# A change to a kernel

A Trainium2 kernel in raw Bass. Each change is traced through the code before it is run; then its result is given, and at the end why.

## The inputs

The reference program's inputs, by name, type and shape:

~~~text
x: float32 [16, 112, 112, 96]
L0_conv_qkv_w: float32 [96, 288]
L0_conv_qkv_b: float32 [288]
L0_conv_proj_w: float32 [96, 96]
L0_conv_proj_b: float32 [96]
L0_conv_rel_bias: float32 [169, 3]
L0_conv_ln1_g: float32 [96]
L0_conv_ln1_b: float32 [96]
L0_conv_ln2_g: float32 [96]
L0_conv_ln2_b: float32 [96]
L0_conv_fc1_w: float32 [96, 384]
L0_conv_fc1_b: float32 [384]
L0_conv_fc2_w: float32 [384, 96]
L0_conv_fc2_b: float32 [96]
L1_conv_dw_kernel: float32 [3, 3, 1, 96]
L1_conv_dw_bias: float32 [96]
L1_conv_pw_kernel: float32 [1, 1, 96, 96]
L1_conv_pw_bias: float32 [96]
L1_conv_gamma: float32 [96]
L1_conv_beta: float32 [96]
L1_conv_moving_mean: float32 [96]
L1_conv_moving_var: float32 [96]
~~~

## The kernel

This version passes the check below. Parts that the changes do not touch are left out, as marked.

~~~python
from contextlib import ExitStack
import numpy as np
import concourse.bass as bass
from concourse import mybir
ALU = mybir.AluOpType
ACT = mybir.ActivationFunctionType
F32 = mybir.dt.float32
AX_X = mybir.AxisListType.X
WS, SHIFT = 7, 3
NT = WS * WS
HW, C, HEADS = 112, 96, 3
HD = C // HEADS
NWIN = HW // WS
TOK = WS * HW
PT_ = WS * NWIN
HALF = TOK // 2
HID = 4 * C
MC = HID // 128
PAIRS = NWIN // 2
PAIR = 64 + NT
SLOTS = HEADS * PAIRS
QUADS = PAIRS // 2
HALVES = ((0, 4), (4, 3))
SCALE = float(HD) ** -0.5
PACKED = ((("q", 1), ("q", 2), ("q", 0), ("k", 0)), (("q", 0), ("k", 0), ("q", 1), ("q", 2)))
HEAD_OF = ((1, 0), (2, 2), (0, 1))
ROWS_OF = ((0, 0), (1, 3), (2, 2))
APART = 2
LN_EPS, BN_EPS = 1e-4, 1e-3
MASKED = -100.0
MAP_W = HW + 2
AREA = 10
AREAS = 6
TOP_ROWS, LOW_ROWS = 5, 2
ACT_NORM = HALVES[0][1]
BIAS_LOADS = NT + 1
UNROLL = 4
def swin_conv_kernel(nc, x, qkv_w, qkv_b, proj_w, proj_b, rel_bias_rt, ln1_g, ln1_b, ln2_g, ln2_b,
                     fc1_w, fc1_b, fc2_w, fc2_b, dw_kernel, dw_bias, pw_kernel, pw_bias, gamma, beta,
                     moving_mean, moving_var, eye, rolled_eye, mask, head_blocks, out):
    B = x.shape[0]
    NS = B * NWIN
    x_chunks = x.rearrange("b h (c j) f -> (b h c) (j f)", j=WS)
    out_rows = out.rearrange("b h w f -> (b h) w f")
    def nth(strip, tiles, tile):
        if strip > NS - 1:
            return tiles * NS
        return tiles * strip + tile + 1
    def wait(eng, sem, count):
        if count <= 0:
            return
        eng.wait_ge(sem, count)
    def has(strip):
        return 0 <= strip < NS
    def steps(eng, step, first=-2):
        for t in range(first, NS + 4):
            step(t, t % UNROLL)
    def area_of_strip(s):
        image, k = divmod(s, NWIN)
        if k == 0:
            return (4 + image % 2) * AREA
        return (3 if k == NWIN - 1 else k % 3) * AREA
    def area_below_strip(s):
        image, k = divmod(s, NWIN)
        return area_of_strip(image * NWIN + (k + 1) % NWIN)
    with ExitStack() as ctx:
        def sb(name, *shape):
            return ctx.enter_context(nc.sbuf_tensor(name, list(shape), F32))
        def sem(name):
            return ctx.enter_context(nc.semaphore(name))
        ident = sb("ident", 128, 128)
        roll = sb("roll", PT_, PT_)
# ... lines 73 to 77 left out
        w1 = sb("w1", C, HID)
        w2 = sb("w2", 128, MC, C)
        wpw = sb("wpw", C + 1, C)
# ... lines 81 to 86 left out
        table_load = sb("table_load", 1, 2)
        x_in = sb("x_in", PT_, 4, WS, C)
        xn = sb("xn", PT_, WS, C)
        x1 = sb("x1", PT_, WS, C)
        x1n = sb("x1n", PT_, WS, C)
# ... lines 92 to 98 left out
        probT = sb("probT", PAIR, HEADS, QUADS, PAIR)
        attnT = sb("attnT", C + 1, NT, NWIN)
        x1T = sb("x1T", C, TOK)
        hT = sb("hT", 128, MC, TOK)
        acc = sb("acc", C + 1, 2, WS, HW)
# ... lines 104 to 111 left out
        bank = [ctx.enter_context(nc.psum_tensor(f"bank{i}", [128, 512], F32)) for i in range(8)]
# ... lines 113 to 116 left out
        x_loaded = [sem(f"x_loaded{i}") for i in range(4)]
        out_stored = [sem(f"out_stored{i}") for i in range(2)]
        xt_psum, q_psum, k_psum, v_psum = sem("xt_psum"), sem("q_psum"), sem("k_psum"), sem("v_psum")
        s_psum, pt_psum, o_psum, proj_psum = sem("s_psum"), sem("pt_psum"), sem("o_psum"), sem("proj_psum")
        x1t_psum, h_psum, y_psum = sem("x1t_psum"), sem("h_psum"), sem("y_psum")
        pw_psum = sem("pw_psum")
        xt_ready, q_ready, k_copied, exp_done = sem("xt_ready"), sem("q_ready"), sem("k_copied"), sem("exp_done")
        k0_moved, half_scored = sem("k0_moved"), sem("half_scored")
        pt_ready, o_ready, x1t_ready = sem("pt_ready"), sem("o_ready"), sem("x1t_ready")
        h_ready, ymap_ready, out_ready = sem("h_ready"), sem("ymap_ready"), sem("out_ready")
        xn_ready, x1n_ready = sem("xn_ready"), sem("x1n_ready")
        s_biased, max_ready, sum_done, rec_ready = sem("s_biased"), sem("max_ready"), sem("sum_done"), sem("rec_ready")
        v_ready, x1_ready = sem("v_ready"), sem("x1_ready")
# ... lines 130 to 137 left out
        xn_rest, x1n_rest = sem("xn_rest"), sem("x1n_rest")
# ... lines 139 to 144 left out
        rows = x1[0:1].rearrange("p j f -> p (j f)")
# ... lines 146 to 153 left out
        def _(sp):
# ... lines 155 to 170 left out
            for dst, src in ((proj_b_row, proj_b), (pw_b_row, pw_bias), (beta_row, beta),
                             (mean_row, moving_mean)):
                sp.dma_start(dst, src.rearrange("(u f) -> u f", u=1)).then_inc(rows_loaded, 16)
            def load(t, phase):
                s = t + 3
                if not has(s):
                    return
                slot = (phase + 3) % UNROLL
                wait(sp, x1_ready, nth(t - 1, 2, 1))
                image, k = s // NWIN, s % NWIN
                first = (image * HW + k * WS + SHIFT) * NWIN
                wrapped = (image * HW + (k + 1) % NWIN * WS) * NWIN
                top = (WS - SHIFT) * NWIN
                dst = x_in[:, slot].rearrange("p j f -> p (j f)")
                sp.dma_start(dst[0:top], x_chunks[first:first + top]).then_inc(x_loaded[slot], 16)
                sp.dma_start(dst[top:PT_], x_chunks[wrapped:wrapped + PT_ - top]).then_inc(x_loaded[slot], 16)
# ... lines 187 to 198 left out
            def move_keys(t):
                if not has(t + 1):
                    return
                for u, (a, b) in enumerate(((96, 64), (32, 0))):
                    wait(sp, q_ready, nth(t + 1, 2, u))
                    sp.dma_start(k0[b:b + HD, :], qk[a:a + HD, u * HALF:(u + 1) * HALF]).then_inc(k0_moved, 16)
            def step(t, phase):
                load(t, phase)
                move_keys(t)
                store(t, phase)
            load(-3, 1)
            load(-2, 2)
            sp.wait_ge(dve_set, 6)
            sp.dma_start(wproj[C:C + 1], proj_row).then_inc(row_moved, 16)
            sp.wait_ge(dve_set, 11)
            sp.dma_start(wpw[C:C + 1], pw_row).then_inc(row_moved, 16)
            sp.wait_ge(pool_cleared, 1)
# ... lines 216 to 229 left out
        def _(pe):
# ... lines 231 to 252 left out
            def scores(t):
                if not has(t):
                    return
                wait(pe, q_ready, nth(t, 2, 1))
                wait(pe, k_copied, nth(t, 1, 0))
                wait(pe, k0_moved, 32 * (t + 1))
                wait(pe, pt_ready, nth(t - 1, 3, 0))
                wait(pe, ymap_ready, nth(t - 2, 2, 0))
                wait(pe, out_ready, nth(t - 5, 2, 1))
# ... lines 262 to 289 left out
            def queries_keys(t):
                if not has(t + 1):
                    return
                wait(pe, xt_ready, nth(t + 1, 2, 1))
                for u in range(2):
                    pe.matmul(bank[3 + u][:, 0:HALF], wqk[:, u, :], xT[:, u * HALF:(u + 1) * HALF],
                              start=True, stop=True).then_inc(q_psum, 1)
                wait(pe, x1_ready, nth(t - 1, 2, 0))
                for u in range(2):
                    mm = pe.matmul(bank[5][64 * u:64 * u + 64, 0:HALF], wk12[:], xT[:, u * HALF:(u + 1) * HALF],
                                   start=True, stop=True)
                mm.then_inc(k_psum, 1)
            def values(t, i):
                if not has(t + 1):
                    return
                if i == 0:
                    wait(pe, ymap_ready, nth(t - 2, 2, 1))
                else:
                    wait(pe, q_ready, nth(t + 1, 2, 0))
                for q in range(2 * i, 2 * i + 2):
                    for side in range(2):
                        for odd in range(2):
                            w = 4 * q + 2 * odd + side
                            at = (2 * (q % 2) + side) * C
                            mm = pe.matmul(bank[(7, 3)[i]][64 * odd:64 * odd + NT, at:at + C],
                                           xT[:, w * NT:(w + 1) * NT], wv[:], start=True, stop=True)
                mm.then_inc(v_psum, 1)
            def turn_x1(t):
                if not has(t - 1):
                    return
                wait(pe, x1n_rest, nth(t - 1, 1, 0))
                for i, (js, b) in enumerate(((range(4, 7), 0), (range(0, 4), 1))):
                    if i == 1:
                        wait(pe, x1n_ready, nth(t - 1, 1, 0))
                    wait(pe, s_biased, nth(t, 3, i))
                    if not has(t):
                        wait(pe, (pt_ready, ymap_ready)[i], (nth(t - 1, 3, 0), nth(t - 2, 2, 0))[i])
                    for a, j in enumerate(js):
                        mm = pe.transpose(bank[b][0:C, a * PT_:(a + 1) * PT_], x1n[:, j, :], ident[0:PT_, 0:PT_])
                    mm.then_inc(x1t_psum, 1)
            def hidden(t, half):
                if not has(t - 1):
                    return
                for i in range(MC * half, MC * (half + 1)):
                    m = i % MC
                    first, n = ((0, 4), (4, 3))[half]
                    if m == 0:
                        wait(pe, x1t_ready, nth(t - 1, 2, 1 - half))
                    if i == 0:
                        wait(pe, k_copied, nth(t + 1, 1, 0))
                    elif i == 1:
                        wait(pe, x1_ready, nth(t - 1, 2, 1))
                    elif i == 2:
                        wait(pe, x1t_ready, nth(t - 1, 2, 0))
                    else:
                        wait(pe, h_ready, nth(t - 1, 6, i - 3))
                    pe.matmul(bank[(5, 6, 0)[m]][:, 0:n * PT_], w1[:, m * 128:(m + 1) * 128],
                              x1T[:, first * PT_:(first + n) * PT_], start=True, stop=True).then_inc(h_psum, 1)
            def second_layer(t, half):
                if not has(t - 1):
                    return
                first, n = ((0, 4), (4, 3))[half]
                b = (1, 7)[half]
                if half == 0:
                    wait(pe, x1t_ready, nth(t - 1, 2, 1))
                    wait(pe, x1_ready, nth(t - 1, 2, 1))
                else:
                    wait(pe, v_ready, nth(t + 1, 2, 0))
                    wait(pe, ymap_ready, nth(t - 2, 2, 1))
                for a in range(n):
                    pe.matmul(bank[b][0:C, a * PT_:(a + 1) * PT_], x1[:, first + a, :], ident[0:PT_, 0:PT_],
                              is_transpose=True, start=(a == 0), stop=False)
                for m in range(MC):
                    wait(pe, h_ready, nth(t - 1, 6, 3 * half + m))
                    mm = pe.matmul(bank[b][0:C, 0:n * PT_], w2[:, m, :], hT[:, m, first * PT_:(first + n) * PT_],
                                   start=False, stop=(m == MC - 1))
                mm.then_inc(y_psum, 1)
            prob_flat = prob[0:PAIR].rearrange("p a m -> p (a m)")
            def turn_probs(t, h):
                wait(pe, p_ready, nth(t, 3, h))
                if h == 0:
                    wait(pe, h_ready, nth(t - 1, 6, 5))
                elif h == 1:
                    wait(pe, v_ready, nth(t + 1, 2, 1))
                else:
                    wait(pe, out_ready, nth(t - 4, 2, 0))
                    wait(pe, q_ready, nth(t + 1, 2, 1))
                for q in range(QUADS):
                    mm = pe.transpose(bank[(0, 3, 4)[h]][0:PAIR, q * PAIR:(q + 1) * PAIR],
                                      prob_flat[:, (h * PAIRS + 2 * q) * 64:][:, 0:PAIR],
                                      ident[0:PAIR, 0:PAIR])
                mm.then_inc(pt_psum, 1)
            def weigh_values(t, phase, g):
                if g == 0:
                    wait(pe, v_ready, nth(t, 2, 1))
                    wait(pe, h_ready, nth(t - 1, 6, 4))
                wait(pe, pt_ready, nth(t, 3, g))
                for q in range(QUADS):
                    for side in range(2):
                        for odd in range(2):
                            rows = slice(64 * odd, 64 * odd + NT)
                            at = (2 * q + side) * NT
                            h = HEAD_OF[g][q // 2]
                            mm = pe.matmul(bank[5 + odd][h * HD:(h + 1) * HD, at:at + NT],
                                           vw[rows, phase % 2, q, side, h * HD:(h + 1) * HD],
                                           probT[rows, g, q, 64 * side:64 * side + NT], start=True, stop=True)
                if g == HEADS - 1:
                    mm.then_inc(o_psum, 1)
            def turn_x(t):
                if not has(t + 2):
                    return
                wait(pe, xn_ready, nth(t + 2, 1, 0))
                wait(pe, xn_rest, nth(t + 2, 1, 0))
                for i, (js, perm, b) in enumerate(((range(3, 7), ident[0:PT_, 0:PT_], 3), (range(0, 3), roll[:], 4))):
                    wait(pe, pt_ready, nth(t, 3, i + 1))
                    wait(pe, q_ready, nth(t + 1, 2, i))
                    wait(pe, v_ready, nth(t + 1, 2, 1))
                    wait(pe, out_ready, nth(t - 4, 2, 0))
                    for a, j in enumerate(js):
                        mm = pe.transpose(bank[b][0:C, a * PT_:(a + 1) * PT_], xn[:, j, :], perm)
                    mm.then_inc(xt_psum, 1)
            def pointwise(t, phase, i):
                if not has(t - 4):
                    return
                first, n = HALVES[i]
                if not has(t):
                    wait(pe, out_ready, nth(t - 5, 2, i))
                if i == 0:
                    wait(pe, tap_done, nth(t - 4, 9, 8))
                    wait(pe, q_ready, nth(t + 1, 2, 1))
                else:
                    wait(pe, s_biased, nth(t, 3, 2))
                for a in range(n):
                    mm = pe.matmul(bank[(4, 2)[i]][0:HW, a * C:(a + 1) * C], acc[:, phase % 2, first + a, :], wpw[:],
                                   start=True, stop=True)
                mm.then_inc(pw_psum, 1)
            def project(t):
                if not has(t):
                    return
                wait(pe, o_ready, nth(t, 1, 0))
                for i, (first, n, b) in enumerate(((0, 4, 5), (4, 3, 6))):
                    for a in range(n):
                        j = first + a
                        col = j - SHIFT if j >= SHIFT else j - SHIFT + WS
                        mm = pe.matmul(bank[b][0:PT_, a * C:(a + 1) * C],
                                       attnT[:, col * WS:(col + 1) * WS, :], wproj[:],
                                       start=True, stop=True)
                    mm.then_inc(proj_psum, 1)
            def step(t, phase):
                scores(t)
                queries_keys(t)
                values(t, 0)
                values(t, 1)
                turn_x1(t)
                pointwise(t, phase, 0)
                hidden(t, 0)
                hidden(t, 1)
                second_layer(t, 0)
                second_layer(t, 1)
                if has(t):
                    for h in range(HEADS):
                        turn_probs(t, h)
                    for h in range(HEADS):
                        weigh_values(t, phase, h)
                turn_x(t)
                pointwise(t, phase, 1)
                project(t)
            steps(pe, step)
        @block.scalar
        def _(act):
# ... lines 460 to 462 left out
            def exps(t, g):
                if not has(t):
                    return
                wait(act, shifted, nth(t, 3, g))
                p = prob[:, g * PAIRS:(g + 1) * PAIRS, 0:NT]
                act.activation(p, p, ACT.Exp).then_inc(exp_done, 1)
# ... lines 469 to 476 left out
            def keys(t):
                if not has(t + 1):
                    return
                wait(act, s_psum, nth(t, 1, 0))
                wait(act, k_psum, nth(t + 1, 1, 0))
                act.activation(k12[:], bank[5][:, 0:HALF], ACT.Identity, bias=bqkv[:, 2:3]).then_inc(k_copied, 1)
            def outputs(t, phase, i):
                if not has(t - 4):
                    return
                slot = phase % 2
                first, n = HALVES[i]
                if i == 0:
                    wait(act, out_stored[slot], 32 * ((t - 4) // 2))
                wait(act, pw_psum, nth(t - 4, 2, i))
                act.copy(o_tile[:, slot, first:first + n],
                         bank[(4, 2)[i]][0:HW, 0:n * C].rearrange("p (r f) -> p r f", r=n)).then_inc(out_ready, 1)
            def normalise(which, s, dst, src, ready):
                b = ln[which]
                wait(act, scale_ready[which], nth(s, 1, 0))
                for j in range(ACT_NORM):
                    last = act.activation(dst[:, j], src[:, j], ACT.Identity, bias=b["offset"][:, j:j + 1],
                                          scale=b["rstd"][:, j:j + 1])
                last.then_inc(ready, 1)
            def x1_turned(t):
                if not has(t - 1):
                    return
                wait(act, h_psum, nth(t - 2, 6, 5))
                for i, (first, n, b) in enumerate(((4, 3, 0), (0, 4, 1))):
                    wait(act, x1t_psum, nth(t - 1, 2, i))
                    act.copy(x1T[:, first * PT_:(first + n) * PT_], bank[b][0:C, 0:n * PT_]).then_inc(x1t_ready, 1)
            def gelus(t):
                if not has(t - 1):
                    return
                wait(act, y_psum, nth(t - 2, 2, 1))
                for i in range(2 * MC):
                    half, m = i // MC, i % MC
                    first, n = ((0, 4), (4, 3))[half]
                    wait(act, h_psum, nth(t - 1, 6, i))
                    act.activation(hT[:, m, first * PT_:(first + n) * PT_], bank[(5, 6, 0)[m]][:, 0:n * PT_],
                                   ACT.Gelu_apprx_tanh, bias=bfc1[:, m:m + 1]).then_inc(h_ready, 1)
            def probs_turned(t, h):
                if not has(t):
                    return
                wait(act, o_psum, nth(t - 1, 1, 0))
                wait(act, pt_psum, nth(t, 3, h))
                act.copy(probT[:, h].rearrange("p q n -> p (q n)"), bank[(0, 3, 4)[h]][0:PAIR, 0:QUADS * PAIR])\
                    .then_inc(pt_ready, 1)
            def attention_out(t):
                if not has(t):
                    return
                wait(act, proj_psum, nth(t - 1, 2, 1))
                wait(act, o_psum, nth(t, 1, 0))
                far = (WS - SHIFT) * WS
                slots = attnT[0:C].rearrange("p n (q o s) -> p o q s n", q=QUADS, o=2)
                outs = [bank[5 + odd][0:C, 0:PAIRS * NT].rearrange("p (q s n) -> p q s n", q=QUADS, s=2)
                        for odd in range(2)]
                for odd in range(2):
                    act.copy(slots[:, odd, :, :, 0:far], outs[odd][:, :, :, 0:far])
                shifted_slots = attnT[0:C].rearrange("p n (q k) -> p q k n", q=QUADS)
                act.copy(shifted_slots[:, :, 1:3, far:], outs[0][:, :, :, far:])
                act.copy(shifted_slots[:, :, 3, far:], outs[1][:, :, 0, far:])
                act.copy(shifted_slots[:, 1:QUADS, 0, far:], outs[1][:, 0:QUADS - 1, 1, far:])
                act.copy(shifted_slots[:, 0, 0, far:], outs[1][:, QUADS - 1, 1, far:]).then_inc(o_ready, 1)
            def x_turned(t, i):
                if not has(t + 2):
                    return
                first, n, b = ((0, 4, 3), (4, 3, 4))[i]
                wait(act, v_psum, nth(t + 1, 2, 1))
                wait(act, xt_psum, nth(t + 2, 2, i))
                src = bank[b][0:C, 0:n * PT_].rearrange("p (n w) -> p n w", w=NWIN)
                dst = xT[:].rearrange("p (w n) -> p n w", w=NWIN)[:, first * WS:(first + n) * WS, :]
                act.copy(dst, src).then_inc(xt_ready, 1)
            def into_map(t, half):
                if not has(t - 1):
                    return
                s = t - 1
                first, n = ((0, 4), (4, 3))[half]
                if half == 0:
                    wait(act, tap_done, nth(t - 4, 9, 8))
                area = area_of_strip(s)
                if s % NWIN == NWIN - 1:
                    parts = [(0, 4, area + 2), (4, 3, area + 7)]
                else:
                    parts = [(0, 7, area + 2)]
                parts.append((5, 2, area_below_strip(s)))
                wait(act, y_psum, nth(s, 2, half))
                src = bank[(1, 7)[half]][0:C, 0:n * PT_].rearrange("p (j r c) -> p j r c", j=n, r=WS)
                for r0, nr, row in parts:
                    dst = ymap[:, row:row + nr, 1:1 + HW].rearrange("p r (c j) -> p j r c", j=WS)
                    last = act.activation(dst[:, first:first + n], src[:, :, r0:r0 + nr, :], ACT.Relu,
                                          bias=cols[:, 4:5])
                last.then_inc(ymap_ready, 1)
            def step(t, phase):
                if has(t - 1):
                    act.activation(table_load[:, 1:2], table_load[:, 0:1], ACT.Gelu_apprx_tanh)
                queries(t)
                keys(t)
                if has(t - 1):
                    wait(act, x1t_psum, nth(t - 2, 2, 1))
                    normalise(1, t - 1, x1n, x1, x1n_ready)
                x1_turned(t)
                outputs(t, phase, 0)
                gelus(t)
                for g in range(3):
                    exps(t, g)
                if has(t + 2):
                    wait(act, xt_psum, nth(t + 1, 2, 1))
                    normalise(0, t + 2, xn, x_in[:, (phase + 2) % UNROLL], xn_ready)
                into_map(t, 0)
                for h in range(HEADS):
                    probs_turned(t, h)
                into_map(t, 1)
                attention_out(t)
                outputs(t, phase, 1)
                x_turned(t, 0)
                x_turned(t, 1)
            steps(act, step)
        @block.vector
        def _(dve):
# ... lines 596 to 598 left out
            for b in (0, 1, 2, 3, 7):
# ... lines 600 to 707 left out
            def values(t, phase, i):
                if not has(t + 1):
                    return
                wait(dve, o_psum, nth(t - 1, 1, 0))
                wait(dve, v_psum, nth(t + 1, 2, i))
                dve.tensor_copy(vw[:, (phase + 1) % 2, 2 * i:2 * i + 2].rearrange("p q s f -> p (q s f)"),
                                bank[(7, 3)[i]][:, 0:4 * C]).then_inc(v_ready, 1)
            def norm_stats(which, s, src, eps):
                b = ln[which]
                for j in range(WS):
                    last = dve.bn_stats(b["stats"][:, j], src[:, j])
                last.then_inc(stats_done[which], 1)
                st = b["stats"]
                wait(dve, stats_done[which], nth(s, 1, 0))
                dve.tensor_tensor(b["sum"][:], st[:, :, 1], st[:, :, 4], ALU.add)
                dve.tensor_tensor(b["diff"][:], st[:, :, 1], st[:, :, 4], ALU.subtract)
                dve.tensor_tensor(b["dev"][:], st[:, :, 2], st[:, :, 5], ALU.add).then_inc(parts_done[which], 1)
                wait(dve, parts_done[which], nth(s, 1, 0))
                dve.tensor_scalar(b["minus_mean"][:], b["sum"][:], -0.5, None, ALU.mult)
                dve.scalar_tensor_tensor(out=b["between"][:], in0=b["diff"][:], scalar=0.25, in1=b["diff"][:],
                                         op0=ALU.mult, op1=ALU.mult)
                dve.tensor_scalar(b["within"][:], b["dev"][:], 1.0 / C, eps, ALU.mult, ALU.add)\
                    .then_inc(halves_done[which], 1)
                wait(dve, halves_done[which], nth(s, 1, 0))
                dve.tensor_tensor(b["var_eps"][:], b["between"][:], b["within"][:], ALU.add)\
                    .then_inc(ln_ready[which], 1)
            def norm_x(t, phase):
                if not has(t + 2):
                    return
                slot = (phase + 2) % UNROLL
                wait(dve, xn_ready, nth(t + 1, 1, 0))
                wait(dve, xn_rest, nth(t + 1, 1, 0))
                wait(dve, x_loaded[slot], 32 * ((t + 2) // UNROLL + 1))
                norm_stats(0, t + 2, x_in[:, slot], LN_EPS)
            def add_x(t, phase):
                if not has(t):
                    return
                wait(dve, y_psum, nth(t - 1, 2, 1))
                wait(dve, x1n_ready, nth(t - 1, 1, 0))
                wait(dve, x1n_rest, nth(t - 1, 1, 0))
                for i, (first, n, b) in enumerate(((0, 4, 5), (4, 3, 6))):
                    wait(dve, proj_psum, nth(t, 2, i))
                    js = slice(first, first + n)
                    dve.tensor_tensor(x1[:, js], bank[b][0:PT_, 0:n * C].rearrange("p (j f) -> p j f", j=n),
                                      x_in[:, phase, js], ALU.add).then_inc(x1_ready, 1)
                wait(dve, x1_ready, nth(t, 2, 1))
                norm_stats(1, t, x1, LN_EPS)
            def step(t, phase):
                for g in range(3):
                    add_bias(t, phase, g)
                for g in range(3):
                    find_max(t, g)
                tap(t, phase, 0)
                tap(t, phase, 1)
                values(t, phase, 0)
                tap(t, phase, 2)
                values(t, phase, 1)
                norm_x(t, phase)
                if t == -1:
                    build_table()
                tap(t, phase, 3)
                for g in range(3):
                    add_up(t, g)
                for i in range(4, 9):
                    tap(t, phase, i)
                add_x(t, phase)
            steps(dve, step)
        @block.gpsimd
        def _(pool):
            pool.memset(bias0, 0.0).then_inc(pool_cleared, 1)
            pool.memset(minus_half[:], -0.5)
            pool.memset(table_load[:], 0.0)
# ... lines 780 to 799 left out
            def root(which, s):
                b = ln[which]
                wait(pool, ln_ready[which], nth(s, 1, 0))
                pool.tensor_tensor(b["rstd"][:], b["var_eps"][:], minus_half[0:PT_], ALU.pow)\
                    .then_inc(rstd_done[which], 1)
                wait(pool, rstd_done[which], nth(s, 1, 0))
                pool.tensor_tensor(b["offset"][:], b["minus_mean"][:], b["rstd"][:], ALU.mult)\
                    .then_inc(scale_ready[which], 1)
            def rest(which, dst, src, done):
                b = ln[which]
                for j in range(ACT_NORM, WS):
                    last = pool.tensor_scalar(dst[:, j], src[:, j], b["minus_mean"][:, j:j + 1],
                                              b["rstd"][:, j:j + 1], ALU.add, ALU.mult)
                last.then_inc(done, 1)
            def step(t, phase):
                if has(t - 1):
                    root(1, t - 1)
                    wait(pool, x1t_psum, nth(t - 2, 2, 1))
                    rest(1, x1n, x1, x1n_rest)
                for g in range(3):
                    shift(t, g)
                if has(t + 2):
                    root(0, t + 2)
                for g in range(3):
                    divide(t, g)
                if has(t + 2):
                    wait(pool, xt_psum, nth(t + 1, 2, 1))
                    rest(0, xn, x_in[:, (phase + 2) % UNROLL], xn_rest)
            steps(pool, step)
_F = "float32"
_BLOCK = "L0_conv_"
_CONV = "L1_conv_"
_INS = ([_BLOCK + n for n in ("qkv_w", "qkv_b", "proj_w", "proj_b", "rel_bias", "ln1_g", "ln1_b", "ln2_g", "ln2_b",
# ... lines 833 to 853 left out
    first, second = slice(0, NT), slice(64, 64 + NT)
# ... lines 855 to 859 left out
def kernel(**inputs):
# ... lines 861 to 864 left out
    def give(name, a):
        a = np.ascontiguousarray(a)
        arrays[name] = a
        args.append(nc.dram_tensor(name, a.shape, mybir.dt.from_np(a.dtype), kind="ExternalInput").ap())
# ... lines 869 to 884 left out
    args.append(nc.dram_tensor("out_0", shape, F32, kind="ExternalOutput").ap())
# ... lines 886 to 889 left out
~~~

## The check

Each version is built for the chip and then run in the instruction-level simulator with its race detector on. The run must end, and the outputs must be finite and agree with the reference within bounds. A version can fail by a data race, a semaphore race, a deadlock, NaN or inf, wrong values, a read of memory that it has not written, or a refusal by the build. The simulator fills memory that was never written with NaN and refuses most reads of bytes that still belong to an earlier tile.

## Change 1, to the kernel above

~~~diff
--- before.py
+++ after.py
@@ -52,7 +52,7 @@
         eng.wait_ge(sem, count)
     def has(strip):
         return 0 <= strip < NS
-    def steps(eng, step, first=-2):
+    def steps(eng, step, first=-3):
         for t in range(first, NS + 4):
             step(t, t % UNROLL)
     def area_of_strip(s):
@@ -87,7 +87,7 @@
         table_load = sb("table_load", 1, 2)
         x_in = sb("x_in", PT_, 4, WS, C)
         xn = sb("xn", PT_, WS, C)
-        x1 = sb("x1", PT_, WS, C)
+        x1 = sb("x1", PT_, 2, WS, C)
         x1n = sb("x1n", PT_, WS, C)
         o_tile = sb("o_tile", HW, 2, WS, C)
         xT = sb("xT", C, TOK)
@@ -142,7 +142,7 @@
         qkv_raw = hT[0:C, 2, C:4 * C]
         proj_row = hT[0:1, 2, 4 * C:5 * C]
         w1_raw = x1T[:, 0:HID]
-        rows = x1[0:1].rearrange("p j f -> p (j f)")
+        rows = x1[0:1, 0].rearrange("p j f -> p (j f)")
         proj_b_row, pw_b_row, beta_row, mean_row = (
             rows[:, i * C:(i + 1) * C] for i in range(4))
         scratch = x1n[0:1].rearrange("p j f -> p (j f)")
@@ -172,11 +172,11 @@
                              (mean_row, moving_mean)):
                 sp.dma_start(dst, src.rearrange("(u f) -> u f", u=1)).then_inc(rows_loaded, 16)
             def load(t, phase):
-                s = t + 3
+                s = t + 4
                 if not has(s):
                     return
-                slot = (phase + 3) % UNROLL
-                wait(sp, x1_ready, nth(t - 1, 2, 1))
+                slot = phase
+                wait(sp, x1_ready, nth(t, 2, 1))
                 image, k = s // NWIN, s % NWIN
                 first = (image * HW + k * WS + SHIFT) * NWIN
                 wrapped = (image * HW + (k + 1) % NWIN * WS) * NWIN
@@ -203,9 +203,10 @@
                     wait(sp, q_ready, nth(t + 1, 2, u))
                     sp.dma_start(k0[b:b + HD, :], qk[a:a + HD, u * HALF:(u + 1) * HALF]).then_inc(k0_moved, 16)
             def step(t, phase):
-                load(t, phase)
                 move_keys(t)
                 store(t, phase)
+                load(t, phase)
+            load(-4, 0)
             load(-3, 1)
             load(-2, 2)
             sp.wait_ge(dve_set, 6)
@@ -256,9 +257,10 @@
                 wait(pe, q_ready, nth(t, 2, 1))
                 wait(pe, k_copied, nth(t, 1, 0))
                 wait(pe, k0_moved, 32 * (t + 1))
-                wait(pe, pt_ready, nth(t - 1, 3, 0))
-                wait(pe, ymap_ready, nth(t - 2, 2, 0))
-                wait(pe, out_ready, nth(t - 5, 2, 1))
+                wait(pe, o_ready, nth(t - 1, 1, 0))
+                wait(pe, h_ready, nth(t - 2, 6, 5))
+                if t < 2:
+                    wait(pe, xt_ready, nth(t + 1, 2, 1))
                 def score(g, w):
                     u = w // PAIRS
                     r = ROWS_OF[g][u]
@@ -292,9 +294,9 @@
                     return
                 wait(pe, xt_ready, nth(t + 1, 2, 1))
                 for u in range(2):
+                    wait(pe, ymap_ready, nth(t - 2, 2, u))
                     pe.matmul(bank[3 + u][:, 0:HALF], wqk[:, u, :], xT[:, u * HALF:(u + 1) * HALF],
                               start=True, stop=True).then_inc(q_psum, 1)
-                wait(pe, x1_ready, nth(t - 1, 2, 0))
                 for u in range(2):
                     mm = pe.matmul(bank[5][64 * u:64 * u + 64, 0:HALF], wk12[:], xT[:, u * HALF:(u + 1) * HALF],
                                    start=True, stop=True)
@@ -302,28 +304,29 @@
             def values(t, i):
                 if not has(t + 1):
                     return
-                if i == 0:
-                    wait(pe, ymap_ready, nth(t - 2, 2, 1))
-                else:
-                    wait(pe, q_ready, nth(t + 1, 2, 0))
+                wait(pe, x1_ready, nth(t - 1, 2, i))
+                if t == 0:
+                    wait(pe, v_ready, nth(t, 2, i))
                 for q in range(2 * i, 2 * i + 2):
                     for side in range(2):
                         for odd in range(2):
                             w = 4 * q + 2 * odd + side
                             at = (2 * (q % 2) + side) * C
-                            mm = pe.matmul(bank[(7, 3)[i]][64 * odd:64 * odd + NT, at:at + C],
+                            mm = pe.matmul(bank[6 + i][64 * odd:64 * odd + NT, at:at + C],
                                            xT[:, w * NT:(w + 1) * NT], wv[:], start=True, stop=True)
                 mm.then_inc(v_psum, 1)
             def turn_x1(t):
                 if not has(t - 1):
                     return
                 wait(pe, x1n_rest, nth(t - 1, 1, 0))
-                for i, (js, b) in enumerate(((range(4, 7), 0), (range(0, 4), 1))):
-                    if i == 1:
+                for i, (js, b) in enumerate(((range(4, 7), 2), (range(0, 4), 5))):
+                    if i == 0:
+                        wait(pe, s_biased, nth(t, 3, 2))
+                        if not has(t):
+                            wait(pe, h_ready, nth(t - 2, 6, 5))
+                    else:
                         wait(pe, x1n_ready, nth(t - 1, 1, 0))
-                    wait(pe, s_biased, nth(t, 3, i))
-                    if not has(t):
-                        wait(pe, (pt_ready, ymap_ready)[i], (nth(t - 1, 3, 0), nth(t - 2, 2, 0))[i])
+                        wait(pe, k_copied, nth(t + 1, 1, 0))
                     for a, j in enumerate(js):
                         mm = pe.transpose(bank[b][0:C, a * PT_:(a + 1) * PT_], x1n[:, j, :], ident[0:PT_, 0:PT_])
                     mm.then_inc(x1t_psum, 1)
@@ -336,28 +339,25 @@
                     if m == 0:
                         wait(pe, x1t_ready, nth(t - 1, 2, 1 - half))
                     if i == 0:
-                        wait(pe, k_copied, nth(t + 1, 1, 0))
+                        wait(pe, xt_ready, nth(t + 2, 2, 1))
                     elif i == 1:
-                        wait(pe, x1_ready, nth(t - 1, 2, 1))
-                    elif i == 2:
                         wait(pe, x1t_ready, nth(t - 1, 2, 0))
-                    else:
+                    elif i > 2:
                         wait(pe, h_ready, nth(t - 1, 6, i - 3))
-                    pe.matmul(bank[(5, 6, 0)[m]][:, 0:n * PT_], w1[:, m * 128:(m + 1) * 128],
+                    pe.matmul(bank[(1, 2, 5)[m]][:, 0:n * PT_], w1[:, m * 128:(m + 1) * 128],
                               x1T[:, first * PT_:(first + n) * PT_], start=True, stop=True).then_inc(h_psum, 1)
             def second_layer(t, half):
                 if not has(t - 1):
                     return
                 first, n = ((0, 4), (4, 3))[half]
-                b = (1, 7)[half]
+                b = (3, 4)[half]
                 if half == 0:
-                    wait(pe, x1t_ready, nth(t - 1, 2, 1))
-                    wait(pe, x1_ready, nth(t - 1, 2, 1))
+                    wait(pe, pt_ready, nth(t, 3, 2))
                 else:
-                    wait(pe, v_ready, nth(t + 1, 2, 0))
-                    wait(pe, ymap_ready, nth(t - 2, 2, 1))
+                    wait(pe, o_ready, nth(t, 1, 0))
+                wait(pe, out_ready, nth(t - 4, 2, half))
                 for a in range(n):
-                    pe.matmul(bank[b][0:C, a * PT_:(a + 1) * PT_], x1[:, first + a, :], ident[0:PT_, 0:PT_],
+                    pe.matmul(bank[b][0:C, a * PT_:(a + 1) * PT_], x1[:, (t - 1) % 2, first + a, :], ident[0:PT_, 0:PT_],
                               is_transpose=True, start=(a == 0), stop=False)
                 for m in range(MC):
                     wait(pe, h_ready, nth(t - 1, 6, 3 * half + m))
@@ -367,22 +367,26 @@
             prob_flat = prob[0:PAIR].rearrange("p a m -> p (a m)")
             def turn_probs(t, h):
                 wait(pe, p_ready, nth(t, 3, h))
-                if h == 0:
-                    wait(pe, h_ready, nth(t - 1, 6, 5))
-                elif h == 1:
-                    wait(pe, v_ready, nth(t + 1, 2, 1))
+                if h < 2:
+                    wait(pe, v_ready, nth(t + 1, 2, h))
+                    if not has(t + 1):
+                        wait(pe, x1_ready, nth(t - 1, 2, h))
                 else:
                     wait(pe, out_ready, nth(t - 4, 2, 0))
-                    wait(pe, q_ready, nth(t + 1, 2, 1))
+                    if not has(t - 4):
+                        wait(pe, q_ready, nth(t + 1, 2, 0))
                 for q in range(QUADS):
-                    mm = pe.transpose(bank[(0, 3, 4)[h]][0:PAIR, q * PAIR:(q + 1) * PAIR],
+                    mm = pe.transpose(bank[(6, 7, 3)[h]][0:PAIR, q * PAIR:(q + 1) * PAIR],
                                       prob_flat[:, (h * PAIRS + 2 * q) * 64:][:, 0:PAIR],
                                       ident[0:PAIR, 0:PAIR])
                 mm.then_inc(pt_psum, 1)
             def weigh_values(t, phase, g):
                 if g == 0:
                     wait(pe, v_ready, nth(t, 2, 1))
-                    wait(pe, h_ready, nth(t - 1, 6, 4))
+                    wait(pe, xt_ready, nth(t + 2, 2, 0))
+                    wait(pe, out_ready, nth(t - 4, 2, 1))
+                    if not has(t - 4):
+                        wait(pe, q_ready, nth(t + 1, 2, 1))
                 wait(pe, pt_ready, nth(t, 3, g))
                 for q in range(QUADS):
                     for side in range(2):
@@ -390,7 +394,7 @@
                             rows = slice(64 * odd, 64 * odd + NT)
                             at = (2 * q + side) * NT
                             h = HEAD_OF[g][q // 2]
-                            mm = pe.matmul(bank[5 + odd][h * HD:(h + 1) * HD, at:at + NT],
+                            mm = pe.matmul(bank[(4, 0)[odd]][h * HD:(h + 1) * HD, at:at + NT],
                                            vw[rows, phase % 2, q, side, h * HD:(h + 1) * HD],
                                            probT[rows, g, q, 64 * side:64 * side + NT], start=True, stop=True)
                 if g == HEADS - 1:
@@ -400,11 +404,10 @@
                     return
                 wait(pe, xn_ready, nth(t + 2, 1, 0))
                 wait(pe, xn_rest, nth(t + 2, 1, 0))
-                for i, (js, perm, b) in enumerate(((range(3, 7), ident[0:PT_, 0:PT_], 3), (range(0, 3), roll[:], 4))):
-                    wait(pe, pt_ready, nth(t, 3, i + 1))
-                    wait(pe, q_ready, nth(t + 1, 2, i))
-                    wait(pe, v_ready, nth(t + 1, 2, 1))
-                    wait(pe, out_ready, nth(t - 4, 2, 0))
+                for i, (js, perm, b) in enumerate(((range(3, 7), ident[0:PT_, 0:PT_], 0), (range(0, 3), roll[:], 1))):
+                    wait(pe, s_biased, nth(t, 3, i))
+                    if t < 0:
+                        wait(pe, xt_ready, nth(t + 1, 2, i))
                     for a, j in enumerate(js):
                         mm = pe.transpose(bank[b][0:C, a * PT_:(a + 1) * PT_], xn[:, j, :], perm)
                     mm.then_inc(xt_psum, 1)
@@ -412,22 +415,21 @@
                 if not has(t - 4):
                     return
                 first, n = HALVES[i]
-                if not has(t):
-                    wait(pe, out_ready, nth(t - 5, 2, i))
                 if i == 0:
                     wait(pe, tap_done, nth(t - 4, 9, 8))
-                    wait(pe, q_ready, nth(t + 1, 2, 1))
-                else:
-                    wait(pe, s_biased, nth(t, 3, 2))
+                wait(pe, q_ready, nth(t + 1, 2, i))
+                if not has(t + 1):
+                    wait(pe, ymap_ready, nth(t - 2, 2, i))
+                    wait(pe, out_ready, nth(t - 5, 2, i))
                 for a in range(n):
-                    mm = pe.matmul(bank[(4, 2)[i]][0:HW, a * C:(a + 1) * C], acc[:, phase % 2, first + a, :], wpw[:],
+                    mm = pe.matmul(bank[3 + i][0:HW, a * C:(a + 1) * C], acc[:, phase % 2, first + a, :], wpw[:],
                                    start=True, stop=True)
                 mm.then_inc(pw_psum, 1)
             def project(t):
                 if not has(t):
                     return
                 wait(pe, o_ready, nth(t, 1, 0))
-                for i, (first, n, b) in enumerate(((0, 4, 5), (4, 3, 6))):
+                for i, (first, n, b) in enumerate(((0, 4, 6), (4, 3, 7))):
                     for a in range(n):
                         j = first + a
                         col = j - SHIFT if j >= SHIFT else j - SHIFT + WS
@@ -440,20 +442,20 @@
                 queries_keys(t)
                 values(t, 0)
                 values(t, 1)
+                pointwise(t, phase, 0)
+                pointwise(t, phase, 1)
+                turn_x(t)
                 turn_x1(t)
-                pointwise(t, phase, 0)
-                hidden(t, 0)
-                hidden(t, 1)
-                second_layer(t, 0)
-                second_layer(t, 1)
                 if has(t):
                     for h in range(HEADS):
                         turn_probs(t, h)
                     for h in range(HEADS):
                         weigh_values(t, phase, h)
-                turn_x(t)
-                pointwise(t, phase, 1)
+                hidden(t, 0)
                 project(t)
+                hidden(t, 1)
+                second_layer(t, 0)
+                second_layer(t, 1)
             steps(pe, step)
         @block.scalar
         def _(act):
@@ -489,7 +491,7 @@
                     wait(act, out_stored[slot], 32 * ((t - 4) // 2))
                 wait(act, pw_psum, nth(t - 4, 2, i))
                 act.copy(o_tile[:, slot, first:first + n],
-                         bank[(4, 2)[i]][0:HW, 0:n * C].rearrange("p (r f) -> p r f", r=n)).then_inc(out_ready, 1)
+                         bank[3 + i][0:HW, 0:n * C].rearrange("p (r f) -> p r f", r=n)).then_inc(out_ready, 1)
             def normalise(which, s, dst, src, ready):
                 b = ln[which]
                 wait(act, scale_ready[which], nth(s, 1, 0))
@@ -501,7 +503,7 @@
                 if not has(t - 1):
                     return
                 wait(act, h_psum, nth(t - 2, 6, 5))
-                for i, (first, n, b) in enumerate(((4, 3, 0), (0, 4, 1))):
+                for i, (first, n, b) in enumerate(((4, 3, 2), (0, 4, 5))):
                     wait(act, x1t_psum, nth(t - 1, 2, i))
                     act.copy(x1T[:, first * PT_:(first + n) * PT_], bank[b][0:C, 0:n * PT_]).then_inc(x1t_ready, 1)
             def gelus(t):
@@ -512,14 +514,14 @@
                     half, m = i // MC, i % MC
                     first, n = ((0, 4), (4, 3))[half]
                     wait(act, h_psum, nth(t - 1, 6, i))
-                    act.activation(hT[:, m, first * PT_:(first + n) * PT_], bank[(5, 6, 0)[m]][:, 0:n * PT_],
+                    act.activation(hT[:, m, first * PT_:(first + n) * PT_], bank[(1, 2, 5)[m]][:, 0:n * PT_],
                                    ACT.Gelu_apprx_tanh, bias=bfc1[:, m:m + 1]).then_inc(h_ready, 1)
             def probs_turned(t, h):
                 if not has(t):
                     return
                 wait(act, o_psum, nth(t - 1, 1, 0))
                 wait(act, pt_psum, nth(t, 3, h))
-                act.copy(probT[:, h].rearrange("p q n -> p (q n)"), bank[(0, 3, 4)[h]][0:PAIR, 0:QUADS * PAIR])\
+                act.copy(probT[:, h].rearrange("p q n -> p (q n)"), bank[(6, 7, 3)[h]][0:PAIR, 0:QUADS * PAIR])\
                     .then_inc(pt_ready, 1)
             def attention_out(t):
                 if not has(t):
@@ -528,7 +530,7 @@
                 wait(act, o_psum, nth(t, 1, 0))
                 far = (WS - SHIFT) * WS
                 slots = attnT[0:C].rearrange("p n (q o s) -> p o q s n", q=QUADS, o=2)
-                outs = [bank[5 + odd][0:C, 0:PAIRS * NT].rearrange("p (q s n) -> p q s n", q=QUADS, s=2)
+                outs = [bank[(4, 0)[odd]][0:C, 0:PAIRS * NT].rearrange("p (q s n) -> p q s n", q=QUADS, s=2)
                         for odd in range(2)]
                 for odd in range(2):
                     act.copy(slots[:, odd, :, :, 0:far], outs[odd][:, :, :, 0:far])
@@ -540,7 +542,7 @@
             def x_turned(t, i):
                 if not has(t + 2):
                     return
-                first, n, b = ((0, 4, 3), (4, 3, 4))[i]
+                first, n, b = ((0, 4, 0), (4, 3, 1))[i]
                 wait(act, v_psum, nth(t + 1, 2, 1))
                 wait(act, xt_psum, nth(t + 2, 2, i))
                 src = bank[b][0:C, 0:n * PT_].rearrange("p (n w) -> p n w", w=NWIN)
@@ -560,43 +562,46 @@
                     parts = [(0, 7, area + 2)]
                 parts.append((5, 2, area_below_strip(s)))
                 wait(act, y_psum, nth(s, 2, half))
-                src = bank[(1, 7)[half]][0:C, 0:n * PT_].rearrange("p (j r c) -> p j r c", j=n, r=WS)
+                src = bank[(3, 4)[half]][0:C, 0:n * PT_].rearrange("p (j r c) -> p j r c", j=n, r=WS)
                 for r0, nr, row in parts:
                     dst = ymap[:, row:row + nr, 1:1 + HW].rearrange("p r (c j) -> p j r c", j=WS)
                     last = act.activation(dst[:, first:first + n], src[:, :, r0:r0 + nr, :], ACT.Relu,
                                           bias=cols[:, 4:5])
                 last.then_inc(ymap_ready, 1)
             def step(t, phase):
-                if has(t - 1):
-                    act.activation(table_load[:, 1:2], table_load[:, 0:1], ACT.Gelu_apprx_tanh)
                 queries(t)
                 keys(t)
-                if has(t - 1):
-                    wait(act, x1t_psum, nth(t - 2, 2, 1))
-                    normalise(1, t - 1, x1n, x1, x1n_ready)
-                x1_turned(t)
+                exps(t, 0)
+                exps(t, 1)
                 outputs(t, phase, 0)
-                gelus(t)
-                for g in range(3):
-                    exps(t, g)
-                if has(t + 2):
-                    wait(act, xt_psum, nth(t + 1, 2, 1))
-                    normalise(0, t + 2, xn, x_in[:, (phase + 2) % UNROLL], xn_ready)
-                into_map(t, 0)
-                for h in range(HEADS):
-                    probs_turned(t, h)
-                into_map(t, 1)
-                attention_out(t)
+                exps(t, 2)
                 outputs(t, phase, 1)
                 x_turned(t, 0)
                 x_turned(t, 1)
+                x1_turned(t)
+                for h in range(HEADS):
+                    probs_turned(t, h)
+                if has(t - 1):
+                    act.activation(table_load[:, 1:2], table_load[:, 0:1], ACT.Gelu_apprx_tanh)
+                attention_out(t)
+                gelus(t)
+                if has(t + 1):
+                    act.activation(table_load[:, 1:2], table_load[:, 0:1], ACT.Exp)
+                if has(t + 3):
+                    wait(act, xt_psum, nth(t + 2, 2, 1))
+                    normalise(0, t + 3, xn, x_in[:, (phase + 3) % UNROLL], xn_ready)
+                into_map(t, 0)
+                if has(t):
+                    wait(act, x1t_psum, nth(t - 1, 2, 1))
+                    normalise(1, t, x1n, x1[:, t % 2], x1n_ready)
+                into_map(t, 1)
             steps(act, step)
         @block.vector
         def _(dve):
             dve.memset(attnT[C:C + 1], 1.0)
             dve.memset(acc[C:C + 1], 1.0)
             dve.memset(ones, 1.0).then_inc(dve_set, 1)
-            for b in (0, 1, 2, 3, 7):
+            for b in (0, 1, 2, 6, 7):
                 last = dve.memset(bank[b][:], 0.0)
             last.then_inc(dve_cleared, 1)
             dve.memset(ymap[:], 0.0).then_inc(dve_cleared, 1)
@@ -711,7 +716,7 @@
                 wait(dve, o_psum, nth(t - 1, 1, 0))
                 wait(dve, v_psum, nth(t + 1, 2, i))
                 dve.tensor_copy(vw[:, (phase + 1) % 2, 2 * i:2 * i + 2].rearrange("p q s f -> p (q s f)"),
-                                bank[(7, 3)[i]][:, 0:4 * C]).then_inc(v_ready, 1)
+                                bank[6 + i][:, 0:4 * C]).then_inc(v_ready, 1)
             def norm_stats(which, s, src, eps):
                 b = ln[which]
                 for j in range(WS):
@@ -732,45 +737,45 @@
                 dve.tensor_tensor(b["var_eps"][:], b["between"][:], b["within"][:], ALU.add)\
                     .then_inc(ln_ready[which], 1)
             def norm_x(t, phase):
-                if not has(t + 2):
-                    return
-                slot = (phase + 2) % UNROLL
-                wait(dve, xn_ready, nth(t + 1, 1, 0))
-                wait(dve, xn_rest, nth(t + 1, 1, 0))
-                wait(dve, x_loaded[slot], 32 * ((t + 2) // UNROLL + 1))
-                norm_stats(0, t + 2, x_in[:, slot], LN_EPS)
+                s = t + 3
+                if not has(s):
+                    return
+                slot = (phase + 3) % UNROLL
+                wait(dve, xn_ready, nth(s - 1, 1, 0))
+                wait(dve, xn_rest, nth(s - 1, 1, 0))
+                wait(dve, x_loaded[slot], 32 * (s // UNROLL + 1))
+                norm_stats(0, s, x_in[:, slot], LN_EPS)
             def add_x(t, phase):
                 if not has(t):
                     return
-                wait(dve, y_psum, nth(t - 1, 2, 1))
+                wait(dve, y_psum, nth(t - 2, 2, 1))
                 wait(dve, x1n_ready, nth(t - 1, 1, 0))
                 wait(dve, x1n_rest, nth(t - 1, 1, 0))
-                for i, (first, n, b) in enumerate(((0, 4, 5), (4, 3, 6))):
+                for i, (first, n, b) in enumerate(((0, 4, 6), (4, 3, 7))):
                     wait(dve, proj_psum, nth(t, 2, i))
                     js = slice(first, first + n)
-                    dve.tensor_tensor(x1[:, js], bank[b][0:PT_, 0:n * C].rearrange("p (j f) -> p j f", j=n),
+                    dve.tensor_tensor(x1[:, t % 2, js], bank[b][0:PT_, 0:n * C].rearrange("p (j f) -> p j f", j=n),
                                       x_in[:, phase, js], ALU.add).then_inc(x1_ready, 1)
                 wait(dve, x1_ready, nth(t, 2, 1))
-                norm_stats(1, t, x1, LN_EPS)
+                norm_stats(1, t, x1[:, t % 2], LN_EPS)
             def step(t, phase):
                 for g in range(3):
                     add_bias(t, phase, g)
                 for g in range(3):
                     find_max(t, g)
                 tap(t, phase, 0)
-                tap(t, phase, 1)
                 values(t, phase, 0)
-                tap(t, phase, 2)
                 values(t, phase, 1)
-                norm_x(t, phase)
                 if t == -1:
                     build_table()
-                tap(t, phase, 3)
                 for g in range(3):
                     add_up(t, g)
-                for i in range(4, 9):
+                for i in range(1, 7):
                     tap(t, phase, i)
                 add_x(t, phase)
+                norm_x(t, phase)
+                tap(t, phase, 7)
+                tap(t, phase, 8)
             steps(dve, step)
         @block.gpsimd
         def _(pool):
@@ -812,19 +817,18 @@
                                               b["rstd"][:, j:j + 1], ALU.add, ALU.mult)
                 last.then_inc(done, 1)
             def step(t, phase):
-                if has(t - 1):
-                    root(1, t - 1)
-                    wait(pool, x1t_psum, nth(t - 2, 2, 1))
-                    rest(1, x1n, x1, x1n_rest)
                 for g in range(3):
                     shift(t, g)
-                if has(t + 2):
-                    root(0, t + 2)
                 for g in range(3):
                     divide(t, g)
-                if has(t + 2):
-                    wait(pool, xt_psum, nth(t + 1, 2, 1))
-                    rest(0, xn, x_in[:, (phase + 2) % UNROLL], xn_rest)
+                if has(t):
+                    root(1, t)
+                    wait(pool, x1t_psum, nth(t - 1, 2, 1))
+                    rest(1, x1n, x1[:, t % 2], x1n_rest)
+                if has(t + 3):
+                    root(0, t + 3)
+                    wait(pool, xt_psum, nth(t + 2, 2, 1))
+                    rest(0, xn, x_in[:, (phase + 3) % UNROLL], xn_rest)
             steps(pool, step)
 _F = "float32"
 _BLOCK = "L0_conv_"
~~~

### Trace

1. Hunks in order.
- `steps` starts at -3.
- `x1` gains a slot dimension (+2688 bytes per partition). `rows` moves to slot 0.
- `load` handles strip t+4, waits `x1_ready` of t, and comes last in the SP step. `load(-4, 0)` is added.
- `scores` swaps its `pt_ready`/`ymap_ready`/`out_ready` waits for `o_ready`, `h_ready` and an early `xt_ready`.
- Banks: q 3/4, k 5, v 6/7, turned x1 2/5, hidden 1/2/5, second layer 3/4, probs 6/7/3, weighted values 4/0, turned x 0/1, pointwise 3/4, project 6/7. The readers change with them.
- PE, ACT, DVE and Pool steps are reordered. Norm of x runs at t+3, and norm of x1 runs in its own step.
- DVE clears banks 0, 1, 2, 6, 7.

2. Does SP load any strip twice? `load(-4,0)`, `load(-3,1)`, `load(-2,2)` fetch strips 0, 1, 2 into slots 0, 1, 2. SP's `steps` call is in left-out lines. Before the change `load(-3,1)` and `load(-2,2)` fetched strips 0 and 1, so a loop starting at -2 would have fetched strip 1 twice. A start at -1 fits both versions, and then `load(-1,3)` fetches strip 3 into slot 3. The unseen line is not guessed further.

3. Are the x_in slots safe? At t=5, `load` writes strip 9 into slot 1 after `x1_ready` 12, when `add_x(5)` has read slot 1. The ACT and Pool reads of strip 5 precede its transposes, hence its projection. DVE at t=6 waits `x_loaded[1]` for 32*(9//4+1)=96: strips 1, 5, 9, two transfers each. The count agrees.

4. First trips. t=-3: DVE takes stats of strip 0, Pool `root(0, 0)`, ACT `normalise` (the `xt_psum` target is not positive). PE has nothing. t=-2: `turn_x` moves strip 0 into banks 0/1. The DVE memsets of those banks precede `ln_ready`, then Pool, then `xn_ready`, which PE waits for. t=-1: q, k, v of strip 0, and strip 1 into banks 0/1 after `xt_ready` of strip 0 through `if t < 0`. The new Exp `table_load` at t=-1 reads Pool's memset; ACT has already waited for Pool's later `scale_ready`, so the bytes are written and ordered.

5. Banks 0, 1, 2. The old waits put score groups 0, 1, 2 there; `score` is left out. At t=5 their earlier readers include `x_turned(4)`, `attention_out(4)` and the gelus of strip 3. `o_ready` of 4 covers the first two, since ACT runs `x_turned` before `attention_out`; `h_ready` nth(3,6,5) covers the gelus. At t=0 and t=1 `xt_ready` is explicit. `turn_x` then waits `s_biased` 0 and 1, and `turn_x1` waits `s_biased` 2. Weighted values in bank 0 wait `xt_ready(t+2)` item 0. Hidden in bank 1 waits `xt_ready(t+2)` item 1, and in bank 2 `x1t_ready` item 0.

At t=NS-2 no `turn_x` runs. PE passed `s_biased(t,3,2)` in `turn_x1`, covering earlier groups on in-order DVE, before weighing into bank 0. At t=NS the explicit `h_ready(t-2,6,5)` replaces the absent scores wait.

6. Bank 5: k of strip 6 at t=5 follows `h_ready` of strip 3. `turn_x1` waits `k_copied(6)`. Hidden m=2 comes after `x1t_ready` item 1, waited at m=0. In the second half `h_ready(t-1,6,i-3)` guards all three banks. Closed.

7. Banks 3 and 4. Queries wait `ymap_ready(t-2,2,u)`, the only read since `second_layer(t-1)`. Pointwise waits `q_ready(t+1,i)`. Probs head 2 waits `out_ready(t-4)` item 0, or `q_ready` item 0 for t below 4; weighing into bank 4 does the same with item 1. The second layer waits `pt_ready(t)` item 2 or `o_ready(t)`, plus `out_ready`. At t=1, queries follow `scores(1)`, which waited `o_ready(0)`, so both banks have been read. At t=NS, pointwise waits ymap of NS-2 and the second layer waits output NS-4; at NS+1, ymap of NS-1 and output NS-4. No pair is left open.

8. Banks 6 and 7. Values at t=0 wait `v_ready(0,2,i)`. From t=1, `x1_ready(t-1,2,i)` covers the project result. Probs wait `v_ready(t+1,2,h)`, with `x1_ready` on the last strip. Project waits `o_ready(t)`, after ACT's prob copies. DVE copies all 128 partitions while v writes rows 0-48 and 64-112, so rows such as 49-63 need the memset; 6 and 7 are now in its list, and 3 does not need it because q writes 128 rows. Whether PE's left-out setup writes bank 6 beside that memset is not visible.

9. Do the SBUF buffers survive? `add_x(t)` overwrites slot t%2, holding strip t-2; `y_psum` nth(t-2,2,1) means its last transpose read is complete. The slot is `(t - 1) % 2` in the second layer and `t % 2` in norm and rest. x1n waits `x1t_psum(t-1)`, xn waits `xt_psum(t+2)`, x1T waits `h_psum(t-2)`, hT waits `y_psum(t-2)`, xT waits `v_psum(t+1)`. The norm scratch waits the previous `x1n_ready`/`x1n_rest`, and similarly for xn. `rows` drops an index and keeps a p, j, f view, so `rearrange` fits.

10. Is there a cycle? Step t: scores need `h_ready(t-2)`, from `gelus(t-1)`. ACT's `outputs` precede `exps(t,2)` and need pointwise, hence tap 8 of strip t-4. The old ACT order (outputs before exps, with DVE's late taps after `add_up`) shows that count cannot be produced in DVE step t, so it belongs to an earlier step. Probs then need DVE `add_up` and Pool `divide`, neither behind add_x. PE weighs, ACT emits `o_ready`, hidden half 0 uses `x1t_ready` already issued, and project follows. Gelus free hidden half 1. DVE `add_x(t)` needs project only; then `norm_x` needs strip t+3, loaded after `x1_ready(t-1)`. Pool supplies both roots in DVE's order, and ACT consumes root 0 then root 1. Pool computes root 1 first and its rest waits only `x1t_psum(t-1)`, issued before probs. `into_map` sits between and waits `y_psum`, which needs gelus and `o_ready`, both earlier on ACT. No cycle.

11. ymap against taps: `tap` is left out. `into_map(t, 0)` formerly followed `norm_x(t)`, thus taps 0-2; it now follows `norm_x(t)` placed after tap 6, so its ordering is stronger, and the explicit `tap_done` wait remains. Pointwise item 1 reads acc earlier than before, after tap 8's wait in item 0 on the same queue.

12. Tail and space: loops end at NS+3, where pointwise handles strip NS-1; `nth` clamps to totals that are reached. Growth of 2688 bytes is small; the total cannot be formed.

13. Weighing: no fault was found in the printed lines. The riskiest new access is the weighted-values write into bank 0 after turned x, closed by `wait(pe, xt_ready, nth(t + 2, 2, 0))`. Residual risk is in the left-out setup around bank 6 and `build_table`. The forecast is a pass.

Verdict before the run: it passes the check (chance of passing: 83 in 100).

### Result

The version passed the check. It also gave the right result on a Trainium2 chip.

## Why change 1 passed

A near version failed with a data race:

~~~text
PsumBankConflict: PSUM bank conflict (core 0): PE WRITE(bank6) and the earlier DVE READ(bank6) both use PSUM bank 6, partitions 0-31, and nothing orders them: the earlier instruction is DVE instruction #72 and engine PE is only synchronized with DVE instructions through #71.
Prior Instruction I-81689 : DVE TensorCopy wait:S[v_psum]>=1 out=[dt.float32@vw_set:[[1536, 128], [1, 384]]] in=[dt.float32@bank6_set:[[512, 128], [1, 384]]]  update:S[v_ready]++1
[cut]
~~~

From that version to this one:

~~~diff
--- before.py
+++ after.py
@@ -306,4 +306,6 @@
                     return
                 wait(pe, x1_ready, nth(t - 1, 2, i))
+                if t == 0:
+                    wait(pe, v_ready, nth(t, 2, i))
                 for q in range(2 * i, 2 * i + 2):
                     for side in range(2):
@@ -419,4 +421,5 @@
                 if not has(t + 1):
                     wait(pe, ymap_ready, nth(t - 2, 2, i))
+                    wait(pe, out_ready, nth(t - 5, 2, i))
                 for a in range(n):
                     mm = pe.matmul(bank[3 + i][0:HW, a * C:(a + 1) * C], acc[:, phase % 2, first + a, :], wpw[:],
~~~

The easiest place to break is the pipeline's start, where bank 6 is reused before any projection exists. At t=-1 `values` writes strip 0's products into `bank[6 + i]`, and DVE copies them out, incrementing `v_ready`. At t=0 PE writes strip 1 into the same bank. `wait(pe, x1_ready, nth(t - 1, 2, i))` has count -1 for item 0, which `wait` skips, and count 0 for item 1. Only `if t == 0: wait(pe, v_ready, nth(t, 2, i))` closes the pair, with counts 1 and 2. From t=1 the `x1_ready` wait has a positive count, and it covers DVE's read of the projection.

The near version lacked that line. Its message names a PE write of bank 6 against a DVE TensorCopy that waits `v_psum>=1` and increments `v_ready`. That is strip 0's first copy; the writer is likely `values(0, 0)`.

The added `out_ready` wait guards banks 3 and 4 at the tail. At t=NS+2 the `ymap_ready` count has stopped at its total, so only `nth(t - 5, 2, i)` orders the new pointwise write after ACT's previous output copy. Its absence alone was not run.

The deciding rule, that two engines on one bank and quadrant must be ordered, stands in the message and in the Trainium skill's PSUM page.

The trace in hindsight. Step 8 decided it: it names `v_ready(0,2,i)` at t=0 and `x1_ready` from t=1, though it never computes the skipped counts -1 and 0. Step 10 is false at "needs project only": `add_x` also waits `y_psum` of t-2 and `x1n_ready` and `x1n_rest` of t-1. All three are produced without needing `add_x(t)`, so no cycle follows. Step 10 is also too wide at "ACT's `outputs` precede `exps(t,2)`": only item 0 does, and item 1 comes after it. Step 11's "stronger" fails at t=NS-3, where `norm_x` formerly ran for strip NS-1 and now does not run, though the explicit `tap_done` wait remains there. Step 7 stops at NS+1 and leaves out NS+2 and NS+3, where the `out_ready` wait alone does the work. Steps 2, 5, 8, 10 and 11 lean on left-out lines: SP's loop start, the score banks, the setup around bank 6, and the taps. The pass settles those doubts for the simulator, and the correct chip result is reported separately.

To carry over. When PSUM banks are reassigned in a software pipeline, compute each guarding wait's count for the first and last trips; where it is zero or negative, or already clamped at its total, find another wait that orders the bank's previous reader.
